# A change to a kernel

A Trainium2 kernel in Tile for eight cores. Each change is traced through the code before it is run; then its result is given, and at the end why.

## The inputs

From the reference program:

~~~python
kernel_name = 'mk_conv_preact_d2_conv_nhwc96_ab3936'
~~~

The reference program's inputs, by name, type and shape, before any split over the cores:

~~~text
x: bfloat16 [16, 64, 64, 96]
L0_conv_W1: bfloat16 [384, 96]
L0_conv_b1: bfloat16 [384]
L0_conv_W2: bfloat16 [96, 384]
L0_conv_b2: bfloat16 [96]
L0_conv_coef: bfloat16 [384, 3]
L1_conv_W_in: bfloat16 [384, 96]
L1_conv_conv_w: bfloat16 [192, 3]
L1_conv_conv_b: bfloat16 [192]
L1_conv_W_x: bfloat16 [38, 192]
L1_conv_W_dt: bfloat16 [192, 6]
L1_conv_b_dt: bfloat16 [192]
L1_conv_A_log: bfloat16 [192, 16]
L1_conv_D: bfloat16 [192]
L1_conv_W_out: bfloat16 [96, 192]
~~~

## The kernel

This version passes the check below.

~~~python
import numpy as np
import concourse.bass as bass
import concourse.tile as tile
from concourse import mybir
BF = mybir.dt.bfloat16
F32 = mybir.dt.float32
AF = mybir.ActivationFunctionType
OP = mybir.AluOpType
H = W = 64
C = 96
L = H * W
HID = 384
NH, NW = 97, 98
NWH = NW // 2
DI, NS, DTR = 192, 16, 6
KP = 512
NCH = L // (2 * KP)
WCOL = L // 2 + 4
def input_shard_spec():
    return {"x": (("core_a", "core_b", "hbm"), None, None, None)}
def _up(n):
    k = np.arange(-32, 33)
    a = 2 * np.pi * (np.arange(n)[:, None] / n - np.arange(64)[None, :] / 64)
    return np.cos(a[:, :, None] * k).sum(-1) / 64
def _down(n):
    k = np.arange(-32, 33)
    r = np.where(np.abs(k) == 32, 0.5, 1.0)
    a = 2 * np.pi * (np.arange(64)[:, None] / 64 - np.arange(n)[None, :] / n)
    return (np.cos(a[:, :, None] * k) * r).sum(-1) / n
def _tables():
    cols, parts = {}, []
    def put(name, a):
        t = np.zeros((128, a.shape[1]), np.float32)
        t[: a.shape[0]] = a
        cols[name] = (sum(p.shape[1] for p in parts), a.shape[1])
        parts.append(t)
    p = np.arange(128)
    put("ident", np.eye(128))
    put("uw", _up(NW).T)
    uh = _up(NH).T
    put("uh0", np.concatenate([uh, 0 * uh]))
    put("uh1", np.concatenate([0 * uh, uh]))
    put("dh", _down(NH).T)
    put("dw", _down(NW).T)
    s8 = np.zeros((128, 248))
    s8[:, 120:128] = np.arange(8)[None, :] == p[:, None] // 16
    put("s8", s8)
    put("eighth", np.full((128, 128), 0.125))
    return np.concatenate(parts, 1).astype(np.float32), cols
def kernel(tc, ins, outs):
    nc = tc.nc
    V, S, G, PE, SP = nc.vector, nc.scalar, nc.gpsimd, nc.tensor, nc.sync
    tab, cols = _tables()
    tabd = nc.inline_tensor(tab)
    gm = np.kron(np.eye(32), np.full((3, 3), 1.0 / 3)).astype(np.float32)
    gmd = nc.inline_tensor(gm)
    from contextlib import ExitStack
    with ExitStack() as es:
        const = es.enter_context(tc.sbuf_pool(name="const", bufs=1))
        big = es.enter_context(tc.sbuf_pool(name="big", bufs=1))
        wk = es.enter_context(tc.sbuf_pool(name="wk", bufs=2))
        ps = es.enter_context(tc.psum_pool(name="ps", bufs=1))
        dram = es.enter_context(tc.tile_pool(name="dram", bufs=1, space=bass.MemoryType.DRAM))
        nbuf = {"A": 2, "B": 2, "Y": 2, "M": 2}
        def bank(tag, name="bk"):
            return ps.tile([128, 512], F32, name=name + tag, tag=tag, bufs=nbuf[tag])
        class Cyc:
            def __init__(self, tags):
                self.tags, self.i = tags, 0
            def __call__(self):
                self.i += 1
                return bank(self.tags[self.i % len(self.tags)])
        xws = {}
        def load_x(b):
            t = big.tile([64, 64, C], BF, name="xw%d" % b, tag="Y")
            for q in range(4):
                SP.dma_start(out=t[:, q * 16 : (q + 1) * 16, :], in_=ins["x"][b, q * 16 : (q + 1) * 16].rearrange("h w c -> w h c"))
            xws[b] = t
        load_x(0)
        tb = const.tile([128, tab.shape[1]], BF, name="tb")
        G.dma_start(out=tb[:], in_=tabd[:, :])
        gmt = const.tile([C, C], F32, name="gmt")
        SP.dma_start(out=gmt[:], in_=gmd[:, :])
        def T(name):
            o, n = cols[name]
            return tb[:, o : o + n]
        ident = T("ident")
        raw = big.tile([128, 2, WCOL], BF, name="raw", tag="dl1_1")
        rawf = raw[:].rearrange("p a b -> p (a b)")
        used = [0]
        def ld(parts, dims, src, eng=None, p0=0):
            n = int(np.prod(dims))
            v = rawf[p0 : p0 + parts, used[0] : used[0] + n]
            used[0] += n
            if len(dims) > 1:
                v = v.rearrange("p (a b) -> p a b", b=dims[-1])
            (eng or SP).dma_start(out=v, in_=src)
            return v
        def tmp(parts, dims):
            n = int(np.prod(dims))
            v = rawf[0:parts, used[0] : used[0] + n]
            used[0] += n
            return v.rearrange("p (a b) -> p a b", b=dims[-1]) if len(dims) > 1 else v
        coef = ld(128, [3, 3], ins["L0_conv_coef"].rearrange("(t p) c -> p t c", p=128), S)
        W1 = ld(128, [3, C], ins["L0_conv_W1"].rearrange("(t p) c -> p t c", p=128), S)
        W2 = ld(C, [HID], ins["L0_conv_W2"][:, :], S)
        b1c = ld(128, [3], ins["L0_conv_b1"].rearrange("(t p) -> p t", p=128), S)
        b1r = const.tile([C + 1, HID], BF, name="b1r")
        S.dma_start(out=b1r[C : C + 1, :], in_=ins["L0_conv_b1"][None, :])
        b2c = ld(C, [1], ins["L0_conv_b2"][:, None], S)
        Win = ld(96, [4, C], ins["L1_conv_W_in"].rearrange("(t p) c -> p t c", p=96))
        cw = ld(96, [2, 3], ins["L1_conv_conv_w"].rearrange("(t p) c -> p t c", p=96))
        Wx = ld(38, [DI], ins["L1_conv_W_x"][:, :])
        Wdt = ld(96, [2, DTR], ins["L1_conv_W_dt"].rearrange("(t p) c -> p t c", p=96))
        Wout = ld(C, [DI], ins["L1_conv_W_out"][:, :])
        def ldvec(name, src, n):
            t = const.tile([128, 2, n], BF, name=name + "b")
            SP.dma_start(out=t[:, 0, :], in_=src[0:128])
            SP.dma_start(out=t[0:64, 1, :], in_=src[128:192])
            SP.dma_start(out=t[64:128, 1, :], in_=src[128:192])
            f = const.tile([128, 2, n], F32, name=name)
            V.tensor_copy(f[:], t[:])
            return f
        convb = ldvec("convb", ins["L1_conv_conv_b"][:, None], 1)
        bdt = ldvec("bdt", ins["L1_conv_b_dt"][:, None], 1)
        Dv = ldvec("Dv", ins["L1_conv_D"][:, None], 1)
        Al = ldvec("Al", ins["L1_conv_A_log"], NS)
        cyc = Cyc(["M", "A", "M", "A", "A", "B"])
        def tr(out, in_, n_in, scale=None):
            t = cyc()
            f = in_.shape[-1]
            PE.matmul(t[0:f, 0:n_in], in_, ident[0:n_in, 0:n_in], start=True, stop=True)
            V.tensor_copy(out, t[0:f, 0:n_in])
        coff = const.tile([128, 3, 3], F32, name="coff")
        V.tensor_copy(coff[:], coef[:])
        b1f = const.tile([128, 3], F32, name="b1f")
        V.tensor_copy(b1f[:], b1c[:])
        b2f = const.tile([C, 1], F32, name="b2f")
        V.tensor_copy(b2f[:], b2c[:])
        w1T = const.tile([C, HID], BF, name="w1T")
        w2T = tmp(128, [3, C])
        w2c1 = tmp(128, [3, C])
        w2c2 = const.tile([128, 3, C], BF, name="w2c2")
        for t in range(3):
            tr(w1T[:, t * 128 : (t + 1) * 128], W1[:, t, :], 128)
            tr(w2T[:, t, :], W2[:, t * 128 : (t + 1) * 128], C)
            V.tensor_scalar(w2c1[:, t, :], w2T[:, t, :], coff[:, t, 1:2], None, OP.mult)
            V.tensor_scalar(w2c2[:, t, :], w2T[:, t, :], coff[:, t, 2:3], None, OP.mult)
        v0 = const.tile([128, 3], BF, name="v0")
        v0f = const.tile([128, 3], F32, name="v0f")
        V.tensor_tensor(v0f[:], coff[:, :, 1], b1f[:], OP.mult)
        V.tensor_tensor(v0[:], v0f[:], coff[:, :, 0], OP.add)
        pm = cyc()
        for t in range(3):
            PE.matmul(pm[0:C, 0:C], W1[:, t, :], w2c1[:, t, :], start=(t == 0), stop=(t == 2))
        Mt = const.tile([C, C], BF, name="Mt")
        V.tensor_copy(Mt[:], pm[0:C, 0:C])
        pm = cyc()
        for t in range(3):
            PE.matmul(pm[0:C, 0:1], w2T[:, t, :], v0[:, t : t + 1], start=(t == 0), stop=(t == 2))
        cst0 = const.tile([C, 1], F32, name="cst0")
        V.tensor_tensor(cst0[:], pm[0:C, 0:1], b2f[:], OP.add)
        mhalf = const.tile([C, 1], F32, name="mhalf")
        V.memset(mhalf[:], -0.5)
        def group_norm(st, b, tag):
            mv = wk.tile([C, 2], F32, name="mv")
            V.bn_aggr(mv[:], st[:])
            m2 = wk.tile([C, 2], F32, name="m2")
            V.tensor_copy(m2[:, 0:1], mv[:, 0:1])
            V.scalar_tensor_tensor(m2[:, 1:2], mv[:, 0:1], mv[:, 0:1], mv[:, 1:2], OP.mult, OP.add)
            yield
            pg = bank("M")
            PE.matmul(pg[0:C, 0:2], gmt[:], m2[:], start=True, stop=True)
            g = wk.tile([C, 2], F32, name="gg")
            S.copy(g[:], pg[0:C, 0:2])
            yield
            va = wk.tile([C, 2], F32, name="va")
            V.tensor_tensor(va[:, 0:1], g[:, 0:1], g[:, 0:1], OP.mult)
            V.tensor_tensor(va[:, 1:2], g[:, 1:2], va[:, 0:1], OP.subtract)
            ad = big.tile([C, 2], F32, name="ad%s%d" % (tag, b))
            V.tensor_scalar(va[:, 0:1], va[:, 1:2], 1e-5, None, OP.add)
            yield
            G.tensor_tensor(ad[:, 0:1], va[:, 0:1], mhalf[:], OP.pow)
            yield
            V.scalar_tensor_tensor(ad[:, 1:2], g[:, 0:1], -1.0, ad[:, 0:1], OP.mult, OP.mult)
            return ad
        x1s, xns = {}, {}
        def evac(i, out, in_):
            if i % 2 == 0:
                S.copy(out, in_)
            else:
                V.tensor_copy(out, in_)
        zts = []
        for i in range(2):
            z = big.tile([C + 1, 5 * NH], BF, name="zt%d" % i)
            G.memset(z[C : C + 1, :], 1.0)
            zts.append(z)
        def stage0(b, bk, both_ev):
            ev = (lambda i, o, n: evac(i, o, n)) if both_ev else (lambda i, o, n: S.copy(o, n))
            xT = big.tile([C, L], BF, name="xT", tag="xT")
            xwT = big.tile([64, C, H], BF, name="xwT%d" % b, tag="xP")
            st = wk.tile([C, 8, 6], F32, name="st")
            for q in range(8):
                if b not in xws:
                    load_x(b)
                xw = xws[b]
                if q % 2 == 0:
                    ev(q // 2, xwT[:, :, q * 8 : q * 8 + 16], xw[:, q * 8 : q * 8 + 16, :].rearrange("p h c -> p c h"))
                t = bk()
                for h in range(8):
                    PE.matmul(t[0:C, h * 64 : (h + 1) * 64], xw[:, q * 8 + h, :], ident[0:64, 0:64], start=True, stop=True)
                ev(q, xT[:, q * 512 : (q + 1) * 512], t[0:C, :])
                yield
                V.bn_stats(st[:, q, :], xT[:, q * 512 : (q + 1) * 512])
            Y = big.tile([128, NWH, C], BF, name="Y", tag="Y")
            uw = T("uw")
            for c0 in range(0, C, 10):
                n = min(10, C - c0)
                t = bk()
                for c in range(c0, c0 + n):
                    for hf in range(2):
                        PE.matmul(t[64 * hf : 64 * hf + 64, (c - c0) * NWH : (c - c0 + 1) * NWH], xwT[:, c, :], uw[0:64, hf * NWH : (hf + 1) * NWH], start=True, stop=True)
                ev(c0 // 10, Y[:, :, c0 : c0 + n], t[:, 0 : n * NWH].rearrange("p (c w) -> p w c", w=NWH))
                yield
            ad = yield from group_norm(st, b, "g")
            w1s = big.tile([C + 1, HID], BF, name="w1s%d" % b)
            V.tensor_scalar(w1s[0:C, :], w1T[:], ad[:, 0:1], None, OP.mult)
            db = wk.tile([C, 1], BF, name="db")
            V.tensor_copy(db[:], ad[:, 1:2])
            yield
            t = bk()
            PE.matmul(t[96:97, 0:HID], db[:], w1T[:], start=True, stop=True)
            V.tensor_tensor(w1s[C : C + 1, :], t[96:97, 0:HID], b1r[C : C + 1, :], OP.add)
            Ms = big.tile([C, C], BF, name="Ms%d" % b)
            V.tensor_scalar(Ms[:], Mt[:], ad[:, 0:1], None, OP.mult)
            t = bk()
            PE.matmul(t[0:C, 0:1], Mt[:], db[:], start=True, stop=True)
            cst = big.tile([C, 1], F32, name="cst%d" % b)
            V.tensor_tensor(cst[:], t[0:C, 0:1], cst0[:], OP.add)
            yield
            P = big.tile([NH, C, NW], BF, name="P", tag="xP")
            uh = [T("uh0"), T("uh1")]
            jobs = [(hf, i0) for hf in range(2) for i0 in range(0, NWH, 5)]
            zs, sqs = {}, {}
            def up(j):
                hf, i0 = jobs[j]
                n = min(5, NWH - i0)
                t = bk()
                for i in range(n):
                    PE.matmul(t[0:C, i * NH : (i + 1) * NH], Y[:, i0 + i, :], uh[hf], start=True, stop=True)
                Z = zts[j % 2]
                ev(1, Z[0:C, 0 : n * NH], t[0:C, 0 : n * NH])
            def one(j):
                n = min(5, NWH - jobs[j][1])
                sqs[j] = sq = wk.tile([128, 3, 5 * NH], BF, name="sq")
                for ht in range(3):
                    t = bk()
                    PE.matmul(t[:, 0 : n * NH], w1s[:, ht * 128 : (ht + 1) * 128], zts[j % 2][:, 0 : n * NH], start=True, stop=True)
                    S.activation(sq[:, ht, 0 : n * NH], t[:, 0 : n * NH], AF.Square)
                    yield
            def two(j):
                hf, i0 = jobs[j]
                n = min(5, NWH - i0)
                sq = sqs.pop(j)
                t = bk()
                for i in range(n):
                    for ht in range(3):
                        PE.matmul(t[0:NH, i * C : (i + 1) * C], sq[:, ht, i * NH : (i + 1) * NH], w2c2[:, ht, :], start=(ht == 0), stop=(ht == 2))
                w0 = hf * NWH + i0
                ev(1, P[:, :, w0 : w0 + n], t[0:NH, 0 : n * C].rearrange("p (w c) -> p c w", c=C))
            for j in range(len(jobs) + 2):
                if j < len(jobs):
                    up(j)
                    yield
                if 1 <= j <= len(jobs):
                    yield from one(j - 1)
                if j >= 2:
                    two(j - 2)
                    yield
            R = big.tile([NW, H, C], BF, name="R", tag="Y")
            dh = T("dh")
            for c0 in range(0, C, 8):
                t = bk()
                for c in range(8):
                    PE.matmul(t[0:NW, c * 64 : (c + 1) * 64], P[:, c0 + c, :], dh[0:NH, :], start=True, stop=True)
                ev(c0 // 8, R[:, :, c0 : c0 + 8], t[0:NW, :].rearrange("p (c h) -> p h c", h=H))
                yield
            x1 = big.tile([C, L + 8], BF, name="x1_%d" % b)
            st = wk.tile([C, 8, 6], F32, name="st")
            dw = T("dw")
            for q in range(8):
                t = bk()
                sl = slice(q * 512, (q + 1) * 512)
                PE.matmul(t[0:C, :], ident[0:C, 0:C], xT[:, sl], start=True, stop=False)
                PE.matmul(t[0:C, :], Ms[:], xT[:, sl], start=False, stop=False)
                for h in range(8):
                    PE.matmul(t[0:C, h * 64 : (h + 1) * 64], R[:, q * 8 + h, :], dw[0:NW, :], start=False, stop=(h == 7))
                S.activation(x1[:, sl], t[0:C, :], AF.Identity, bias=cst[:])
                yield
                V.bn_stats(st[:, q, :], x1[:, sl])
            V.tensor_copy(x1[:, L : L + 1], x1[:, 0:1])
            ad = yield from group_norm(st, b, "h")
            xn = big.tile([C, L + 2], BF, name="xn", tag="xT")
            V.memset(xn[:, 0:2], 0.0)
            for q in range(2):
                V.tensor_scalar(xn[:, 2 + q * L // 2 : 2 + (q + 1) * L // 2], x1[:, q * L // 2 : (q + 1) * L // 2], ad[:, 0:1], ad[:, 1:2], OP.mult, OP.add)
                if q == 0:
                    yield
            x1s[b], xns[b] = x1, xn
            yield
        wide = Cyc(["M", "A", "B", "M", "A", "Y", "B", "Y"])
        narrow = Cyc(["M"])
        s8 = T("s8")
        s0 = stage0(0, wide, True)
        for _ in range(19):
            next(s0)
        cwf = const.tile([96, 2, 3], F32, name="cwf")
        V.tensor_copy(cwf[:], cw[:])
        WcT = const.tile([C, 3, 320], BF, name="WcT")
        WzT = const.tile([C, 320], BF, name="WzT")
        for w in (WcT[:, :, 128:192], WcT[:, :, 256:320], WzT[:, 128:192], WzT[:, 256:320]):
            G.memset(w, 0.0)
        def w2(w, ph):
            return w[:, 192 - 64 * ph : 320 - 64 * ph]
        def trw(w, t, in_):
            if t == 0:
                tr(w[:, 0:96], in_, 96)
            else:
                x_ = cyc()
                PE.matmul(x_[0:96, 0:96], in_, ident[0:96, 0:96], start=True, stop=True)
                V.tensor_copy(w[:, 96:128], x_[0:96, 0:32])
                V.tensor_copy(w[:, 192:256], x_[0:96, 32:96])
        for t in range(2):
            for k in range(3):
                wsc = wk.tile([96, C], BF, name="wsc")
                V.tensor_scalar(wsc[:], Win[:, t, :], cwf[:, t, k : k + 1], None, OP.mult)
                trw(WcT[:, k, :], t, wsc[:])
            trw(WzT, t, Win[:, 2 + t, :])
        WdtT = tmp(DTR, [DI])
        for t in range(2):
            tr(WdtT[:, t * 96 : (t + 1) * 96], Wdt[:, t, :], 96)
        def both(out, lhs_of, rhs):
            n = rhs.shape[-1]
            t = cyc()
            PE.matmul(t[:, 0:n], lhs_of(0, 128), rhs, start=True, stop=True)
            V.tensor_copy(out[:, 0, :], t[:, 0:n])
            t = cyc()
            PE.matmul(t[0:64, 0:n], lhs_of(128, 192), rhs, start=True, stop=True)
            PE.matmul(t[64:128, 0:n], lhs_of(128, 192), rhs, start=True, stop=True)
            V.tensor_copy(out[:, 1, :], t[:, 0:n])
        Wd = const.tile([128, 2, 320], BF, name="Wd")
        V.memset(Wd[:], 0.0)
        both(Wd[:, :, 0:128], lambda a, b: Wx[0:DTR, a:b], WdtT[:, 0:128])
        both(Wd[:, :, 192:256], lambda a, b: Wx[0:DTR, a:b], WdtT[:, 128:192])
        def phases(src, n, name):
            t = const.tile([128, 2, n], BF, name=name)
            V.memset(t[:], 0.0)
            for ph in range(2):
                r = slice(64 * ph, 64 * ph + 64)
                V.tensor_copy(t[r, ph, :], src[r, 1, :])
            return t
        WdP = phases(Wd, 320, "WdP")
        WxT = const.tile([128, 2, 38], BF, name="WxT")
        both(WxT, lambda a, b: Wx[:, a:b], ident[0:38, 0:38])
        WoT = const.tile([128, 2, C], BF, name="WoT")
        both(WoT, lambda a, b: Wout[:, a:b], ident[0:C, 0:C])
        WoP = phases(WoT, C, "WoP")
        WB = const.tile([128, 2, 128], BF, name="WB")
        WC = const.tile([128, 2, 128], BF, name="WC")
        for i, (dst, o) in enumerate(((WB, DTR), (WC, DTR + NS))):
            for h in range(2):
                V.tensor_copy(dst[:, h, :].rearrange("p (a n) -> p a n", n=NS), WxT[:, h, None, o : o + NS].to_broadcast([128, 8, NS]))
        WBP, WCP = phases(WB, 128, "WBP"), phases(WC, 128, "WCP")
        Ae = const.tile([128, 2, NS], F32, name="Ae")
        S.activation(Ae[:], Al[:], AF.Exp)
        Aneg = const.tile([128, 2, NS], BF, name="Aneg")
        V.tensor_scalar(Aneg[:], Ae[:], -1.0, None, OP.mult)
        selA = const.tile([128, 2, 128, NS], BF, name="selA")
        for h in range(2):
            V.tensor_tensor(selA[:, h], ident[:, :, None].to_broadcast([128, 128, NS]), Aneg[:, h, None, :].to_broadcast([128, 128, NS]), OP.mult)
        selP = const.tile([128, 64, NS], BF, name="selP")
        V.tensor_tensor(selP[:], selA[:, 1, 0:64], selA[:, 1, 64:128], OP.add)
        dD = const.tile([128, 2, 128], BF, name="dD")
        for h in range(2):
            V.tensor_scalar(dD[:, h, :], ident, Dv[:, h, 0:1], None, OP.mult)
        for _ in s0:
            pass
        mam = {}
        chain = [None]
        manual = [False]
        ublast = [None]
        def prelude(b, bk, bk3):
            xn = xns[b]
            a1 = {n: big.tile([128, 2, WCOL], BF, name=n + "1_%d" % b) for n in ("xc", "dl")}
            a2 = {n: big.tile([128, WCOL], BF, name=n + "2_%d" % b) for n in ("xc", "dl")}
            mam[b] = (a1, a2)
            for n in ("xc", "dl"):
                V.memset(a1[n][:, :, 0:2], 0.0)
                V.memset(a2[n][:, 0:2], 0.0)
            def off(ph, c):
                return (c * KP + 1) if ph == 0 else (c * KP + 2)
            def mv(ph, c, k):
                s = 2 * c * KP + ph + k
                return xn[:, s : s + 2 * KP - 1 : 2]
            def grouped(acts, mm):
                if manual[0]:
                    for f in acts:
                        f()
                    return
                after = mm
                with tc.high_priority():
                    for f in acts:
                        a_ = f()
                        if after is mm:
                            tc.add_manual_dep(a_.ins, mm.ins.name, mybir.DependencyInfo(mybir.DependencyClass.Sync, mybir.DependencyReason.DATA), reason="one table load")
                            after = chain[0]
                        if after is not None:
                            tc.add_manual_dep(a_.ins, after.ins.name, mybir.DependencyInfo(mybir.DependencyClass.NoSync, mybir.DependencyReason.DATA), reason="one table load")
                        after = a_
                chain[0] = after
            def act(dst, src, fn, bias):
                return lambda: S.activation(dst, src, fn, **({"bias": bias} if bias is not None else {}))
            def acts_of(n, fn, c, t, t2, bias):
                r = []
                for ph in range(2):
                    o = off(ph, c)
                    r.append(act(a1[n][:, ph, o : o + KP], t[ph][:, :], fn, bias[:, 0, :] if bias is not None else None))
                for ph in range(2):
                    o = off(ph, c)
                    q = slice(64 * ph, 64 * ph + 64)
                    r.append(act(a2[n][q, o : o + KP], t2[q, :], fn, bias[q, 1, :] if bias is not None else None))
                return r
            def silu(n, wts, bias, c):
                k_ = len(wts)
                t = []
                for ph in range(2):
                    t.append(bk())
                    for i, (w, k) in enumerate(wts):
                        PE.matmul(t[ph][:, :], w[:, 0:128], mv(ph, c, k), start=(i == 0), stop=(i == k_ - 1))
                    yield "hold"
                t2 = bk3()
                for i, (w, k) in enumerate(wts):
                    for ph in range(2):
                        mm = PE.matmul(t2[:, :], w2(w, ph), mv(ph, c, k), start=(i == 0 and ph == 0), stop=(i == k_ - 1 and ph == 1))
                grouped(acts_of(n, AF.Silu, c, t, t2, bias), mm)
                yield
            def wrap(n):
                V.tensor_copy(a1[n][:, 0, L // 2 + 1 : L // 2 + 2], a1[n][:, 0, 1:2])
                V.tensor_copy(a2[n][0:64, L // 2 + 1 : L // 2 + 2], a2[n][0:64, 1:2])
            def xc(c):
                yield from silu("xc", [(WcT[:, k, :], k) for k in range(3)], convb, c)
                if c == 0:
                    wrap("xc")
            def z(c):
                yield from silu("z", [(WzT[:, :], 2)], None, c)
                if c == 0:
                    wrap("z")
            def dl(c):
                t = []
                for ph in range(2):
                    t.append(bk())
                    o = off(ph, c)
                    PE.matmul(t[ph][:, :], Wd[:, 0, 0:128], a1["xc"][:, ph, o : o + KP], start=True, stop=False)
                    PE.matmul(t[ph][:, :], WdP[:, ph, 0:128], a2["xc"][:, c * KP + 1 + ph : c * KP + 1 + ph + KP], start=False, stop=True)
                    yield "hold"
                t2 = bk3()
                for ph in range(2):
                    o = off(ph, c)
                    PE.matmul(t2[:, :], w2(Wd[:, 0, :], ph), a1["xc"][:, ph, o : o + KP], start=(ph == 0), stop=False)
                    mm = PE.matmul(t2[:, :], w2(WdP[:, ph, :], ph), a2["xc"][:, c * KP + 1 + ph : c * KP + 1 + ph + KP], start=False, stop=(ph == 1))
                grouped(acts_of("dl", AF.Softplus, c, t, t2, bdt), mm)
                yield
                if c == 0:
                    wrap("dl")
            return {"xc": xc, "dl": dl, "z": z}
        dir2s = [big.tile([128, KP], BF, name="dir2_%d" % i) for i in range(2)]
        for t in dir2s:
            G.memset(t[64:128, :], 0.0)
        hcs = {b: big.tile([128, 24], F32, name="hc%d" % b) for b in range(2)}
        preps = {}
        usl, uul = slice(2, KP + 2), slice(1, KP + 1)
        def spans(c):
            k0 = c * KP
            return k0, slice(k0 + 2, k0 + 2 + KP), slice(k0 + 1, k0 + 1 + KP)
        def prep(b, c):
            a1, a2 = mam[b]
            k0, sh, un = spans(c)
            def bc(Wt, WtP, ph, sl):
                t = bank("M")
                PE.matmul(t[:, :], Wt[:, 0, :], a1["xc"][:, ph, sl], start=True, stop=False)
                PE.matmul(t[:, :], WtP[:, ph, :], a2["xc"][:, sl], start=False, stop=True)
                return t
            u1 = wk.tile([128, 2, KP + 2], BF, name="u1")
            u2 = wk.tile([128, KP + 2], BF, name="u2")
            sl = slice(k0, k0 + KP + 2)
            V.tensor_tensor(u1[:], a1["dl"][:, :, sl], a1["xc"][:, :, sl], OP.mult)
            yield
            Bt = wk.tile([128, 2, KP], BF, name="Bt")
            Ct = wk.tile([128, 2, KP], BF, name="Ct")
            S.copy(Bt[:, 0, :], bc(WB, WBP, 0, un)[:, :])
            yield
            S.copy(Bt[:, 1, :], bc(WB, WBP, 1, sh)[:, :])
            V.tensor_tensor(u2[:], a2["dl"][:, sl], a2["xc"][:, sl], OP.mult)
            yield
            S.copy(Ct[:, 0, :], bc(WC, WCP, 0, sh)[:, :])
            yield
            S.copy(Ct[:, 1, :], bc(WC, WCP, 1, sh)[:, :])
            dp1 = wk.tile([128, KP], BF, name="dp1")
            V.tensor_tensor(dp1[:], a1["dl"][:, 0, un], a1["dl"][:, 1, sh], OP.add)
            yield
            cb = wk.tile([128, KP], BF, name="cb", bufs=1)
            V.tensor_tensor(cb[:], Ct[:, 0, :], bc(WB, WBP, 0, sh)[:, :], OP.mult)
            if c == NCH - 1:
                V.memset(Ct[:, 0, KP - 1 : KP], 0.0)
            dp2 = wk.tile([128, KP], BF, name="dp2")
            S.copy(dp2[0:64, :], a2["dl"][0:64, un])
            S.copy(dp2[64:128, :], a2["dl"][64:128, sh])
            yield
            pS = bank("M")
            PE.matmul(pS[:, :], T("eighth"), cb[:], start=True, stop=True)
            dir1 = wk.tile([128, KP], BF, name="dir1")
            dir2 = dir2s[c % 2]
            V.tensor_tensor(dir1[:], u1[:, 0, usl], pS[:, :], OP.mult)
            V.tensor_tensor(dir2[0:64, :], u2[0:64, usl], pS[0:64, :], OP.mult)
            preps[b, c] = (u1, u2, dp1, dp2, Bt, Ct, dir1, dir2)
            yield
        groups = [(b, c, g) for b in range(2) for c in range(NCH) for g in range(24)]
        NG = len(groups)
        gs = {}
        ygs = {}
        def at(i):
            b, c, gg = groups[i]
            a1, a2 = mam[b]
            k0, sh, un = spans(c)
            u1, u2, dp1, dp2, Bt, Ct, dir1, dir2 = preps[b, c]
            o = {"b": b, "c": c, "gg": gg, "Bt": Bt, "Ct": Ct}
            if gg < 16:
                g = gg
                o["lE"] = o["lO"] = o["lS"] = selA[:, 0, 8 * g : 8 * g + 8].rearrange("p d n -> p (d n)")
                o["mS"] = dp1
                o["mE"], o["mO"] = a1["dl"][:, 0, sh], a1["dl"][:, 1, sh]
                o["uE"], o["uO"] = u1[8 * g : 8 * g + 8, 0, :], u1[8 * g : 8 * g + 8, 1, :]
            else:
                g = gg - 16
                o["lE"] = selA[:, 1, 8 * g : 8 * g + 8].rearrange("p d n -> p (d n)")
                o["lO"] = selA[:, 1, 64 + 8 * g : 72 + 8 * g].rearrange("p d n -> p (d n)")
                o["lS"], o["mS"] = selP[:, 8 * g : 8 * g + 8].rearrange("p d n -> p (d n)"), dp2
                o["mE"] = o["mO"] = a2["dl"][:, sh]
                o["uE"], o["uO"] = u2[8 * g : 8 * g + 8, :], u2[64 + 8 * g : 72 + 8 * g, :]
            return o
        def f_load(i):
            o = gs[i] = at(i)
            ub = o["ub"] = wk.tile([128, 2, KP], BF, name="ub", bufs=3)
            SP.dma_start(out=ub[:, 0, :], in_=o["uE"][:, None, uul].to_broadcast([8, 16, KP]))
            ublast[0] = SP.dma_start(out=ub[:, 1, :], in_=o["uO"][:, None, usl].to_broadcast([8, 16, KP]))
        def f_exp(i):
            o = gs[i]
            for n, l, mv_, dt in (("aE", "lE", o["mE"], BF), ("aO", "lO", o["mO"], BF), ("aS", "lS", o["mS"][:], F32)):
                t = bank("A")
                PE.matmul(t[:, :], o[l], mv_, start=True, stop=True)
                o[n] = wk.tile([128, KP], dt, name=n)
                S.activation(o[n][:], t[:, :], AF.Exp)
        def f_bb(i):
            o = gs[i]
            o["bb"] = wk.tile([128, 2, KP], BF, name="bb")
            V.tensor_tensor(o["bb"][:], o["ub"][:], o["Bt"][:], OP.mult)
        def f_m(i):
            o = gs[i]
            o["m"] = wk.tile([128, KP], BF, name="m")
            V.tensor_tensor(o["m"][:], o["aO"][:], o["bb"][:, 0, :], OP.mult)
        def f_pB(i):
            o = gs[i]
            o["pB"] = bank("B")
            PE.matmul(o["pB"][:, :], ident, o["bb"][:, 1, :], start=True, stop=False)
            PE.matmul(o["pB"][:, :], ident, o["m"][:], start=False, stop=True)
        def f_scan(i):
            o = gs[i]
            o["hh"] = wk.tile([128, KP], BF, name="hh")
            hc = hcs[o["b"]]
            gg = o["gg"]
            V.tensor_tensor_scan(o["hh"][:], o["aS"][:], o["pB"][:, :], 0.0 if o["c"] == 0 else hc[:, gg : gg + 1], OP.mult, OP.add)
        def f_q1(i):
            o = gs[i]
            gg = o["gg"]
            if o["c"] < NCH - 1:
                G.tensor_copy(hcs[o["b"]][:, gg : gg + 1], o["hh"][:, KP - 1 : KP])
            o["q1"] = wk.tile([128, KP], BF, name="q1")
            G.tensor_tensor(o["q1"][:], o["Ct"][:, 1, :], o["hh"][:], OP.mult)
        def f_ca(i):
            o = gs[i]
            o["ca"] = wk.tile([128, KP], BF, name="ca")
            G.tensor_tensor(o["ca"][:], o["Ct"][:, 0, :], o["aE"][:], OP.mult)
        def f_q0(i):
            o = gs[i]
            o["q0"] = wk.tile([128, KP], BF, name="q0")
            V.tensor_tensor(o["q0"][:], o["ca"][:], o["hh"][:], OP.mult)
        pYs = {}
        def f_y(i):
            o = gs.pop(i)
            b, c, gg = groups[i]
            a1, a2 = mam[b]
            k0, sh, un = spans(c)
            dir1, dir2 = preps[b, c][6:8]
            if gg == 0:
                pY = pYs[b, c, 0] = [bank("Y"), bank("Y")]
                PE.matmul(pY[0][:, :], dD[:, 0, :], a1["xc"][:, 0, sh], start=True, stop=False, skip_group_check=True)
                PE.matmul(pY[0][:, :], ident, dir1[:], start=False, stop=False, skip_group_check=True)
                PE.matmul(pY[1][:, :], dD[:, 0, :], a1["xc"][:, 1, sh], start=True, stop=False, skip_group_check=True)
            elif gg == 16:
                pY = pYs[b, c, 1] = [bank("Y")]
                PE.matmul(pY[0][:, :], dD[:, 1, :], a2["xc"][:, sh], start=True, stop=False, skip_group_check=True)
                PE.matmul(pY[0][:, :], ident, dir2[:], start=False, stop=False, skip_group_check=True)
            if gg < 16:
                yE, yO = pYs[b, c, 0]
                iE = iO = gg
            else:
                yE = yO = pYs[b, c, 1][0]
                iE, iO = gg - 16, gg - 8
            last = gg in (15, 23)
            PE.matmul(yE[:, :], s8[:, 120 - 8 * iE : 248 - 8 * iE], o["q0"][:], start=False, stop=last and gg == 15, skip_group_check=True)
            PE.matmul(yO[:, :], s8[:, 120 - 8 * iO : 248 - 8 * iO], o["q1"][:], start=False, stop=last, skip_group_check=True)
        def gate(b, c, part):
            a1, a2 = mam[b]
            k0, sh, un = spans(c)
            pY = pYs.pop((b, c, part))
            if part == 0:
                yg1 = wk.tile([128, 2, KP], BF, name="yg1", bufs=1)
                for ph in range(2):
                    V.tensor_tensor(yg1[:, ph, :], pY[ph][:, :], a1["z"][:, ph, sh], OP.mult)
                ygs[b, c] = [yg1]
            else:
                yg2 = wk.tile([128, KP], BF, name="yg2", bufs=1)
                V.tensor_tensor(yg2[:], pY[0][:, :], a2["z"][:, sh], OP.mult)
                ygs[b, c].append(yg2)
        def proj(b, c):
            x1 = x1s[b]
            k0, sh, un = spans(c)
            yg1, yg2 = ygs.pop((b, c))
            ob = wk.tile([128, 8, C], BF, name="ob")
            obv = ob[:].rearrange("p (q two) c -> p q two c", two=2)
            for ph in (1, 0):
                t = bank("M")
                for q in range(4):
                    o = t[:, q * C : (q + 1) * C]
                    x0 = 2 * k0 + 2 + 2 * q - ph
                    PE.matmul(o, yg1[:, ph, q::4], WoT[:, 0, :], start=True, stop=False)
                    PE.matmul(o, yg2[:, q::4], WoP[:, ph, :], start=False, stop=False)
                    PE.matmul(o, x1[:, x0 : x0 + 1017 : 8], ident[0:C, 0:C], start=False, stop=True)
                S.copy(obv[:, :, 1 - ph, :], t[:, 0 : 4 * C].rearrange("p (q c) -> p q c", c=C))
                yield
            gather(b, c, ob)
            yield
        out_flat = outs[0].rearrange("(r two) h w c -> r two (h w c)", two=2)
        stores = []
        def gather(b, c, ob):
            t0 = 2 * c * KP + 1
            n = 8 * C
            final = b == 1 and c == NCH - 1
            if final:
                every = big.tile([128, 8, n], BF, name="every", tag="xP")
                pat = "R p f -> S p R f"
                slot = lambda r: every[:, r, :]
            else:
                every = dram.tile([8, 128, n], BF, name="every%d_%d" % (b, c))
                pat = "R p f -> S R p f"
                slot = lambda r: every[r]
            with tc.collective(replica_groups=[list(range(8))], shared_outs=[every[:]], sems=1) as cc:
                (recv,) = cc.sems
                cc.remote_dma_broadcast_einops(every[:], ob[:].rearrange("p i c -> p (i c)"), remote_sem=recv, repeat=pat)
                cc.wait_inc(recv, 16, acquire=[every[:]])
            def store(r):
                if c < NCH - 1:
                    d = SP.dma_start(out=out_flat[r, b, t0 * C : (t0 + 2 * KP) * C].rearrange("(p f) -> p f", p=128), in_=slot(r))
                else:
                    d = SP.dma_start(out=out_flat[r, b, t0 * C : t0 * C + 127 * n].rearrange("(p f) -> p f", p=127), in_=slot(r)[0:127])
                    SP.dma_start(out=out_flat[r : r + 1, b, t0 * C + 127 * n : L * C], in_=slot(r)[127:128, 0 : 7 * C])
                    SP.dma_start(out=out_flat[r : r + 1, b, 0:C], in_=slot(r)[127:128, 7 * C : n])
                tc.add_manual_dep(d.ins, ublast[0].ins.name, mybir.DependencyInfo(mybir.DependencyClass.NoSync, mybir.DependencyReason.DATA), reason="spread the stores")
            def last():
                SP.dma_start(out=out_flat[:, b, t0 * C : t0 * C + 127 * n].rearrange("r (p f) -> p r f", p=127), in_=every[0:127])
                S.dma_start(out=out_flat[:, b, t0 * C + 127 * n : L * C][None], in_=every[127:128, :, 0 : 7 * C])
                S.dma_start(out=out_flat[:, b, 0:C][None], in_=every[127:128, :, 7 * C : n])
            if final:
                last()
            else:
                stores.append([5])
                for r in range(8):
                    stores.extend([(store, r), [1]])
        def step_store():
            if stores:
                if isinstance(stores[0], list):
                    stores[0][0] -= 1
                    if stores[0][0] == 0:
                        stores.pop(0)
                else:
                    f, r = stores.pop(0)
                    f(r)
        tags3 = lambda: bank("A")
        def run(gen):
            for _ in gen:
                pass
        def zalloc(b):
            a1, a2 = mam[b]
            a1["z"] = big.tile([128, 2, WCOL], BF, name="z1_%d" % b, tag="z1")
            a2["z"] = big.tile([128, WCOL], BF, name="z2_%d" % b, tag="z2")
        mk = prelude(0, wide, wide)
        for n in ("xc", "dl"):
            for c in range(NCH):
                run(mk[n](c))
        zalloc(0)
        for c in range(NCH):
            run(mk["z"](c))
        run(prep(0, 0))
        mk1 = {}
        def first():
            yield from stage0(1, narrow, False)
            mk1.update(prelude(1, narrow, tags3))
            for n, c in (("xc", 0), ("xc", 1), ("xc", 2), ("dl", 0), ("dl", 1)):
                yield from mk1[n](c)
            yield from prep(1, 0)
        def second():
            yield from mk1["xc"](3)
            yield from mk1["dl"](2)
            yield from prep(1, 1)
            zalloc(1)
            yield from mk1["z"](0)
            yield from mk1["z"](1)
            yield from mk1["dl"](3)
        urgent = []
        for c in range(1, NCH):
            urgent.append((24 * c - 16, lambda c=c: prep(0, c)))
        urgent.append((NG // 2 + 30, lambda: mk1["z"](2)))
        urgent.append((NG // 2 + 34, lambda: prep(1, 2)))
        urgent.append((NG // 2 + 50, lambda: mk1["z"](3)))
        urgent.append((NG // 2 + 58, lambda: prep(1, 3)))
        NP = 8 + 10 + 7 + 20 * 5 + 12 + 8 + 7 + 15 + 7
        bg = [first(), NP, 0]
        active = []
        held = [None]
        def one_step(gen):
            try:
                held[0] = gen if next(gen) == "hold" else None
                return True
            except StopIteration:
                held[0] = None
                return False
        def fillers(i):
            budget = 1
            if i == NG // 2:
                assert bg[0] is None, "the second batch is late"
                bg[:] = [second(), 32, 0]
            for s_, g in [u for u in urgent if u[0] <= i]:
                urgent.remove((s_, g))
                active.append(g())
            if i < NG // 2:
                want = bg[1] * (i + 1) / 86
            else:
                want = 2 * (i - NG // 2)
            n_bg = 0
            while bg[0] is not None and bg[2] < want and (held[0] is None or held[0] is bg[0]):
                bg[2] += 1
                if not one_step(bg[0]):
                    bg[0] = None
            if active and (held[0] is None or held[0] is active[0]):
                if not one_step(active[0]):
                    active.pop(0)
        ET = mybir.EngineType
        manual[0] = True
        ok = lambda i: 0 <= i < NG
        with tc.manual_schedule(engines={ET.PE, ET.Activation, ET.DVE, ET.Pool}):
            for i in range(-4, NG + 3):
                if ok(i + 4):
                    f_load(i + 4)
                if ok(i + 2):
                    f_exp(i + 2)
                if ok(i):
                    f_scan(i)
                p = i - 2
                if ok(p) and groups[p][2] in (15, 23):
                    b, c, gg = groups[p]
                    gate(b, c, 0 if gg == 15 else 1)
                    if gg == 23:
                        active.insert(0 if held[0] is None else 1, proj(b, c))
                if ok(i):
                    f_q1(i)
                if ok(i + 1):
                    f_m(i + 1)
                    f_ca(i + 1)
                if i >= 0:
                    fillers(i)
                if ok(i + 1):
                    f_pB(i + 1)
                if ok(i - 1):
                    f_y(i - 1)
                if ok(i + 2):
                    f_bb(i + 2)
                if ok(i):
                    f_q0(i)
                step_store()
            while active:
                if not one_step(active[0]):
                    active.pop(0)
        while stores:
            step_store()
~~~

## The check

Each version is built for the chip and then run in the instruction-level simulator with its race detector on. The run must end, and the outputs must be finite and agree with the reference within bounds. A version can fail by a data race, a semaphore race, a deadlock, NaN or inf, wrong values, a read of memory that it has not written, or a refusal by the build. The simulator fills memory that was never written with NaN and refuses most reads of bytes that still belong to an earlier tile. Tile gives a tile its slot at its first write; tiles of one tag take their slots in the order in which the code first writes them, while other ready work may be reordered; a deadlock over slots is found when the kernel is built. The race detector takes semaphore waits and drains, with what follows from them, as order. Queue order serves between TensorE's matmuls and transposes, except in the row-tile case below; on another engine it does not order a compute instruction's write after an earlier compute instruction's read, whatever the distance. It also counts as data races, when nothing orders them, two engines on one PSUM bank and 32-partition quadrant, reads included; two matmuls from different row tiles of one tiling mode into one bank and quadrant; and two Pool instructions in which different Q7 cores both read or both write the same 16 partitions, the cores being counted from each operand's start partition. A wait on an engine's compute instruction covers its earlier compute instructions. Most reads of SBUF or PSUM bytes last written under another tensor's name are refused, padding included.

## Change 1, to the kernel above

~~~diff
--- before.py
+++ after.py
@@ -375,11 +375,18 @@
         S.activation(Ae[:], Al[:], AF.Exp)
         Aneg = const.tile([128, 2, NS], BF, name="Aneg")
         V.tensor_scalar(Aneg[:], Ae[:], -1.0, None, OP.mult)
-        selA = const.tile([128, 2, 128, NS], BF, name="selA")
-        for h in range(2):
-            V.tensor_tensor(selA[:, h], ident[:, :, None].to_broadcast([128, 128, NS]), Aneg[:, h, None, :].to_broadcast([128, 128, NS]), OP.mult)
+        selA = const.tile([128, 128, NS], BF, name="selA")
+        V.tensor_tensor(selA[:], ident[:, :, None].to_broadcast([128, 128, NS]), Aneg[:, 0, None, :].to_broadcast([128, 128, NS]), OP.mult)
+        two_i = wk.tile([128, 64], BF, name="two_i", bufs=1)
+        V.tensor_tensor(two_i[:], ident[:, 0:64], ident[:, 64:128], OP.add)
         selP = const.tile([128, 64, NS], BF, name="selP")
-        V.tensor_tensor(selP[:], selA[:, 1, 0:64], selA[:, 1, 64:128], OP.add)
+        V.tensor_tensor(selP[:], two_i[:, :, None].to_broadcast([128, 64, NS]), Aneg[:, 1, None, :].to_broadcast([128, 64, NS]), OP.mult)
+        Ag = const.tile([128, 24], BF, name="Ag")
+        SP.dma_start(out=Ag[:], in_=ins["L1_conv_A_log"].rearrange("(g d) n -> (d n) g", d=8))
+        Agf = const.tile([128, 24], F32, name="Agf")
+        S.activation(Agf[:], Ag[:], AF.Exp)
+        Acol = const.tile([128, 24], F32, name="Acol")
+        V.tensor_scalar(Acol[:], Agf[:], -1.0, None, OP.mult)
         dD = const.tile([128, 2, 128], BF, name="dD")
         for h in range(2):
             V.tensor_scalar(dD[:, h, :], ident, Dv[:, h, 0:1], None, OP.mult)
@@ -443,7 +450,7 @@
                     for ph in range(2):
                         mm = PE.matmul(t2[:, :], w2(w, ph), mv(ph, c, k), start=(i == 0 and ph == 0), stop=(i == k_ - 1 and ph == 1))
                 grouped(acts_of(n, AF.Silu, c, t, t2, bias), mm)
-                yield
+                yield "cool"
             def wrap(n):
                 V.tensor_copy(a1[n][:, 0, L // 2 + 1 : L // 2 + 2], a1[n][:, 0, 1:2])
                 V.tensor_copy(a2[n][0:64, L // 2 + 1 : L // 2 + 2], a2[n][0:64, 1:2])
@@ -469,7 +476,7 @@
                     PE.matmul(t2[:, :], w2(Wd[:, 0, :], ph), a1["xc"][:, ph, o : o + KP], start=(ph == 0), stop=False)
                     mm = PE.matmul(t2[:, :], w2(WdP[:, ph, :], ph), a2["xc"][:, c * KP + 1 + ph : c * KP + 1 + ph + KP], start=False, stop=(ph == 1))
                 grouped(acts_of("dl", AF.Softplus, c, t, t2, bdt), mm)
-                yield
+                yield "cool"
                 if c == 0:
                     wrap("dl")
             return {"xc": xc, "dl": dl, "z": z}
@@ -493,7 +500,8 @@
             u1 = wk.tile([128, 2, KP + 2], BF, name="u1")
             u2 = wk.tile([128, KP + 2], BF, name="u2")
             sl = slice(k0, k0 + KP + 2)
-            V.tensor_tensor(u1[:], a1["dl"][:, :, sl], a1["xc"][:, :, sl], OP.mult)
+            V.tensor_tensor(u1[:, 0, :], a1["dl"][:, 0, sl], a1["xc"][:, 0, sl], OP.mult)
+            V.tensor_tensor(u1[:, 1, 1 : KP + 1], a1["dl"][:, 1, sh], a1["xc"][:, 1, sh], OP.mult)
             yield
             Bt = wk.tile([128, 2, KP], BF, name="Bt")
             Ct = wk.tile([128, 2, KP], BF, name="Ct")
@@ -518,7 +526,7 @@
             yield
             pS = bank("M")
             PE.matmul(pS[:, :], T("eighth"), cb[:], start=True, stop=True)
-            dir1 = wk.tile([128, KP], BF, name="dir1")
+            dir1 = wk.tile([128, KP], BF, name="dir1", bufs=1)
             dir2 = dir2s[c % 2]
             V.tensor_tensor(dir1[:], u1[:, 0, usl], pS[:, :], OP.mult)
             V.tensor_tensor(dir2[0:64, :], u2[0:64, usl], pS[0:64, :], OP.mult)
@@ -535,39 +543,52 @@
             u1, u2, dp1, dp2, Bt, Ct, dir1, dir2 = preps[b, c]
             o = {"b": b, "c": c, "gg": gg, "Bt": Bt, "Ct": Ct}
             if gg < 16:
-                g = gg
-                o["lE"] = o["lO"] = o["lS"] = selA[:, 0, 8 * g : 8 * g + 8].rearrange("p d n -> p (d n)")
+                r = slice(8 * gg, 8 * gg + 8)
+                o["lS"] = selA[:, r].rearrange("p d n -> p (d n)")
                 o["mS"] = dp1
-                o["mE"], o["mO"] = a1["dl"][:, 0, sh], a1["dl"][:, 1, sh]
-                o["uE"], o["uO"] = u1[8 * g : 8 * g + 8, 0, :], u1[8 * g : 8 * g + 8, 1, :]
+                o["u"] = [(u1[r, :, 1 : KP + 1], 2)]
+                o["d"] = [(a1["dl"][r, :, sh], 2)]
             else:
                 g = gg - 16
-                o["lE"] = selA[:, 1, 8 * g : 8 * g + 8].rearrange("p d n -> p (d n)")
-                o["lO"] = selA[:, 1, 64 + 8 * g : 72 + 8 * g].rearrange("p d n -> p (d n)")
-                o["lS"], o["mS"] = selP[:, 8 * g : 8 * g + 8].rearrange("p d n -> p (d n)"), dp2
-                o["mE"] = o["mO"] = a2["dl"][:, sh]
-                o["uE"], o["uO"] = u2[8 * g : 8 * g + 8, :], u2[64 + 8 * g : 72 + 8 * g, :]
+                r, r2 = slice(8 * g, 8 * g + 8), slice(64 + 8 * g, 72 + 8 * g)
+                o["lS"], o["mS"] = selP[:, r].rearrange("p d n -> p (d n)"), dp2
+                o["u"] = [(u2[r, uul], 1), (u2[r2, usl], 1)]
+                o["d"] = [(a2["dl"][r, sh], 1), (a2["dl"][r2, sh], 1)]
             return o
-        def f_load(i):
+        def bcast(t, parts):
+            for k, (src, n) in enumerate(parts):
+                if n == 2:
+                    d = SP.dma_start(out=t[:], in_=src[:, None, :, :].to_broadcast([8, 16, 2, KP]))
+                else:
+                    d = SP.dma_start(out=t[:, k, :], in_=src[:, None, :].to_broadcast([8, 16, KP]))
+            return d
+        def f_loadd(i):
             o = gs[i] = at(i)
-            ub = o["ub"] = wk.tile([128, 2, KP], BF, name="ub", bufs=3)
-            SP.dma_start(out=ub[:, 0, :], in_=o["uE"][:, None, uul].to_broadcast([8, 16, KP]))
-            ublast[0] = SP.dma_start(out=ub[:, 1, :], in_=o["uO"][:, None, usl].to_broadcast([8, 16, KP]))
+            o["db"] = wk.tile([128, 2, KP], BF, name="dbc", bufs=3)
+            bcast(o["db"], o["d"])
+        def f_loadu(i):
+            o = gs[i]
+            o["ub"] = wk.tile([128, 2, KP], BF, name="ub", bufs=3)
+            ublast[0] = bcast(o["ub"], o["u"])
         def f_exp(i):
             o = gs[i]
-            for n, l, mv_, dt in (("aE", "lE", o["mE"], BF), ("aO", "lO", o["mO"], BF), ("aS", "lS", o["mS"][:], F32)):
-                t = bank("A")
-                PE.matmul(t[:, :], o[l], mv_, start=True, stop=True)
-                o[n] = wk.tile([128, KP], dt, name=n)
-                S.activation(o[n][:], t[:, :], AF.Exp)
+            t = o["tS"] = bank("A")
+            PE.matmul(t[:, :], o["lS"], o["mS"][:], start=True, stop=True)
+            ab = wk.tile([128, 2, KP], BF, name="ab", bufs=3)
+            S.activation(ab[:], o["db"][:], AF.Exp, scale=Acol[:, o["gg"] : o["gg"] + 1])
+            o["aE"], o["aO"] = ab[:, 0, :], ab[:, 1, :]
+        def f_expS(i):
+            o = gs[i]
+            o["aS"] = wk.tile([128, KP], F32, name="aS")
+            S.activation(o["aS"][:], o.pop("tS")[:, :], AF.Exp)
         def f_bb(i):
             o = gs[i]
             o["bb"] = wk.tile([128, 2, KP], BF, name="bb")
             V.tensor_tensor(o["bb"][:], o["ub"][:], o["Bt"][:], OP.mult)
         def f_m(i):
             o = gs[i]
-            o["m"] = wk.tile([128, KP], BF, name="m")
-            V.tensor_tensor(o["m"][:], o["aO"][:], o["bb"][:, 0, :], OP.mult)
+            o["m"] = wk.tile([128, KP], BF, name="m", bufs=1)
+            V.tensor_tensor(o["m"][:], o["aO"], o["bb"][:, 0, :], OP.mult)
         def f_pB(i):
             o = gs[i]
             o["pB"] = bank("B")
@@ -589,7 +610,7 @@
         def f_ca(i):
             o = gs[i]
             o["ca"] = wk.tile([128, KP], BF, name="ca")
-            G.tensor_tensor(o["ca"][:], o["Ct"][:, 0, :], o["aE"][:], OP.mult)
+            G.tensor_tensor(o["ca"][:], o["Ct"][:, 0, :], o["aE"], OP.mult)
         def f_q0(i):
             o = gs[i]
             o["q0"] = wk.tile([128, KP], BF, name="q0")
@@ -636,7 +657,7 @@
             x1 = x1s[b]
             k0, sh, un = spans(c)
             yg1, yg2 = ygs.pop((b, c))
-            ob = wk.tile([128, 8, C], BF, name="ob")
+            ob = wk.tile([128, 8, C], BF, name="ob", bufs=1)
             obv = ob[:].rearrange("p (q two) c -> p q two c", two=2)
             for ph in (1, 0):
                 t = bank("M")
@@ -737,9 +758,13 @@
         bg = [first(), NP, 0]
         active = []
         held = [None]
+        cool = [0]
         def one_step(gen):
             try:
-                held[0] = gen if next(gen) == "hold" else None
+                r = next(gen)
+                held[0] = gen if r == "hold" else None
+                if r == "cool":
+                    cool[0] = 2
                 return True
             except StopIteration:
                 held[0] = None
@@ -753,28 +778,34 @@
                 urgent.remove((s_, g))
                 active.append(g())
             if i < NG // 2:
-                want = bg[1] * (i + 1) / 86
+                want = bg[1] * (i + 1) / 80
             else:
                 want = 2 * (i - NG // 2)
-            n_bg = 0
-            while bg[0] is not None and bg[2] < want and (held[0] is None or held[0] is bg[0]):
+            if cool[0]:
+                cool[0] -= 1
+                return
+            while bg[0] is not None and bg[2] < want and not cool[0] and (held[0] is None or held[0] is bg[0]):
                 bg[2] += 1
                 if not one_step(bg[0]):
                     bg[0] = None
-            if active and (held[0] is None or held[0] is active[0]):
+            if active and not cool[0] and (held[0] is None or held[0] is active[0]):
                 if not one_step(active[0]):
                     active.pop(0)
         ET = mybir.EngineType
         manual[0] = True
         ok = lambda i: 0 <= i < NG
         with tc.manual_schedule(engines={ET.PE, ET.Activation, ET.DVE, ET.Pool}):
-            for i in range(-4, NG + 3):
+            for i in range(-5, NG + 3):
+                if ok(i + 5):
+                    f_loadd(i + 5)
                 if ok(i + 4):
-                    f_load(i + 4)
-                if ok(i + 2):
-                    f_exp(i + 2)
+                    f_loadu(i + 4)
+                if ok(i + 3):
+                    f_exp(i + 3)
                 if ok(i):
                     f_scan(i)
+                if ok(i + 2):
+                    f_expS(i + 2)
                 p = i - 2
                 if ok(p) and groups[p][2] in (15, 23):
                     b, c, gg = groups[p]
~~~

### Trace

1. The diff, hunk by hunk.
   - Constants: `selA` loses its second half. `two_i` (wk, one slot), a new `selP`, `Ag`, `Agf` and `Acol` are added.
   - `silu` and `dl`: the last `yield` becomes `yield "cool"`.
   - `prep`: `u1` is written by two instructions, the second only at columns 1 to KP. `dir1` gets `bufs=1`.
   - Group functions: `f_load` splits into `f_loadd` (tag `dbc`, 3 slots) and `f_loadu`. `f_exp` writes `ab` (3 slots) from SBUF and leaves bank tag "A" in `tS` for `f_expS`. `m` gets one slot.
   - `f_ca` takes `o["aE"]` as a view, and `ob` gets `bufs=1`.
   - `one_step` and `fillers`: a `cool` counter is added and the divisor goes from 86 to 80.
   - Main loop: it starts at -5, with loads at i+5 and i+4, `f_exp(i + 3)`, and `f_expS(i + 2)` after `f_scan(i)`.

2. Constants. `"(g d) n -> (d n) g"` on [192, 16] gives partition d*16+n with stride 1 and column g with stride 128. That is the order of `to_broadcast([8, 16, KP])`. `two_i[p, j]` is 1 at p=j and p=64+j; multiplied by `Aneg[:, 1]`, it equals the sum of the two removed `selA` slices. `Acol[:, gg:gg+1]` is a [128,1] per-partition scale, an operand form that the Trainium skill's ScalarE page describes for ACTIVATE. All 24 columns are written before use. The values agree.

3. `u1`. Are columns 0 and KP+1 of phase 1 read unwritten? The reads are `u1[r, :, 1 : KP + 1]` and `u1[:, 0, usl]`. Phase 0 is written whole. Phase 1 columns 1 to KP hold the products at `sh`, the same data that the old `usl` slice took. No unwritten byte is read.

4. Space, in bytes per partition. Growth: `dbc` 6144, `ab` 6144, small tiles about 384. Loss: `aE` and `aO` 4096, `selA` 4096, `dir1` 1024, `m` 1024, `ob` 1536. Net is about +896. Adding the old pools with 32-byte rounding gives const about 24256, big about 123872, wk about 63360, so 211488. The new total is about 212384 against about 208 KiB. Tight, but it fits by this sum.

5. Slots of the group tiles. `dbc` of group j is written at i=j-5 and read at j-3, and its slot is wanted at j-2. `ab` is written at j-3 and last read by `f_m` and `f_ca` at j-1; its reuse is at j. `aS` of j+2 is written at iteration j after `f_scan(j)`. Two "A" banks hold `tS(i+2)` and `tS(i+3)`, and `f_expS(i+2)` frees one before a filler takes a third. `m` of j is written at j-1 and read by `f_pB(j)` in the same iteration. These rotations close in program order.

6. First half of the fillers. Does `first()` finish by i=96? Its yields are 150 in `stage0`, 15 in the five silu/dl steps and 7 in `prep`, with the end at step 173. The want is 174*(i+1)/80. Step 153 (the first "cool") falls at i=69. Two iterations return, then i=72 reaches 156, i=75 reaches 159, i=78 reaches 162, i=81 reaches 165, and i=84 runs to 173. The assertion at 96 holds. `preps[1, 0]` is needed by `f_loadd(96)` at i=91 and exists.

7. `active` in that stretch. `proj(0, 2)` is inserted at i=73 (p=71). It is shut out by `cool` until i=84 and then runs from i=84. The next writer of `yg1` is `gate(0, 3, 0)` at i=89. It finishes ahead, with a few iterations to spare. The same question is sharper in the second half.

8. Second half. At i=96 `bg[:] = [second(), 32, 0]` and the want is 2*(i-96). At i=97 (p=95) `gate(0, 3, 1)` runs and `proj(0, 3)` is inserted into `active`. The steps of `second()` are xc(3) 1-3, dl(2) 4-6, prep(1,1) 7-13, z(0) 14-16, z(1) 17-19, dl(3) 20-22, end 23.
   - i=97, want 2: steps 1 and 2, both "hold". `held[0]` is `bg[0]`, so `active` is barred.
   - i=98, want 4: step 3, "cool", `cool[0] = 2`. `active` is barred by `not cool[0]`.
   - i=99, 100: `cool[0] -= 1` and `return`, before the `active` lines.
   - i=101, want 10: steps 4, 5, 6, cool. 102 and 103 return.
   - i=104, want 16: steps 7 to 16. Step 16 is z(0)'s "cool". 105 and 106 return.
   - i=107, want 22: steps 17 to 19, cool. 108 and 109 return.
   - i=110, want 28: steps 20 to 22, cool. 111 and 112 return.
   - i=113: step 23 ends `second()`; only now does `active` take its first step of `proj(0, 3)`.
   So every working iteration ends in hold or cool, and `proj(0, 3)` does not move for sixteen iterations.

9. Who needs it earlier? `yg1 = wk.tile([128, 2, KP], BF, name="yg1", bufs=1)` has one slot. `gate(1, 0, 0)` is called when p=96+15=111, that is at the top of i=113, before `fillers(113)`. Its DVE write needs the slot of `yg1` of (0, 3), released only after all of its readers: the matmuls in both `ph` steps of `proj(0, 3)`. Those are issued at i=113 (`ph`=1) and i=114 (`ph`=0).

10. Can the gate simply wait until they run? The block is `tc.manual_schedule(engines={ET.PE, ET.Activation, ET.DVE, ET.Pool})`, so each queue keeps the code's order. DVE at i=113: the gate, then `f_m(114)`. PE at i=113: `proj` step 1, then `f_pB(114)`, whose second matmul reads `o["m"]`. PE at i=114: `proj` step 2. Thus the gate waits for `proj` step 2, that step stands behind `f_pB(114)`, which waits for `f_m(114)`, which stands behind the gate. The cycle is closed and depends on no timing.

11. Did the earlier code avoid it? Without `cool`, i=99 runs steps 5 and 6; step 6 leaves `held` None, so `proj(0, 3)` starts at i=99 and both `ph` steps are issued well before 113. The starvation is therefore new with `cool`.

12. Remaining places. `dir1` with one slot: (0,1) is written near i=14, after `f_y(0)` at i=1 has read (0,0); closed. `ob` with one slot only delays the next `proj` copies. The loads, scales and values hold. The certain fault is the slot cycle on `yg1`, found when the kernel is built. The forecast is a deadlock.

Verdict before the run: it deadlocks (chance of passing: 6 in 100).

### Result

The version deadlocked.

~~~text
concourse.bass_interp.DeadlockException: Deadlock detected!
Tile yg1_6921 (needed by I-6922, InstTensorTensor from kernel.py::650) is waiting for a slot of tag 'yg1' (without tag= or offset=, a tile's tag is its name) of pool 'wk' (bufs=1); all of that tag's slots are held by yg1_6106.
Tile ub_6961 (needed by I-6962, InstDMACopy from kernel.py::563) is waiting for a slot of tag 'ub' (without tag= or offset=, a tile's tag is its name) of pool 'wk' (bufs=3); all of that tag's slots are held by ub_6850, ub_6880, ub_6910.
Tile ab_6966 (needed by I-6967, InstActivation from kernel.py::578) is waiting for a slot of tag 'ab' (without tag= or offset=, a tile's tag is its name) of pool 'wk' (bufs=3); all of that tag's slots are held by ab_6855, ab_6885, ab_6915.
Tile dbc_7002 (needed by I-7003, InstDMACopy from kernel.py::561) is waiting for a slot of tag 'dbc' (without tag= or offset=, a tile's tag is its name) of pool 'wk' (bufs=3); all of that tag's slots are held by dbc_6877, dbc_6907, dbc_6958.
If the tiles on a line above must be live at the same time, raise bufs= for their tag or give some of them another tag.
Core 0, ins I-6923, InstTensorTensor from kernel.py::650 deadlocked waiting for instruction I-6922, InstTensorTensor from kernel.py::650 to start in instruction I-6923
Core 0, ins I-6928, InstTensorTensor from kernel.py::591 deadlocked waiting for instruction I-6923, InstTensorTensor from kernel.py::650 to start in instruction I-6928
Core 0, ins I-6948, InstMatmult from kernel.py::596 deadlocked waiting for instruction I-6928, InstTensorTensor from kernel.py::591 to complete in instruction I-6948
Core 0, ins I-6950, InstMatmult from kernel.py::632 deadlocked waiting for instruction I-6948, InstMatmult from kernel.py::596 to start in instruction I-6950
Core 0, ins I-6951, InstMatmult from kernel.py::633 deadlocked waiting for instruction I-6950, InstMatmult from kernel.py::632 to start in instruction I-6951
[cut]
~~~

## Trying a fix

Steps 8 to 10 found this fault. `yg1_6921`, wanted by I-6922, finds the only slot held by `yg1_6106`; I-6928 (line 591, `f_m`) stands behind the gate and I-6948 (line 596, `f_pB`) waits for it. The repair must issue both `ph` steps of `proj(0, 3)` before i=113; the cooled iterations can.

~~~diff
--- before.py
+++ after.py
@@ -784,4 +784,6 @@
             if cool[0]:
                 cool[0] -= 1
+                if active and held[0] is None and not one_step(active[0]):
+                    active.pop(0)
                 return
             while bg[0] is not None and bg[2] < want and not cool[0] and (held[0] is None or held[0] is bg[0]):
~~~

`proj(0, 3)` now issues its `ph` steps at i=99 and i=100, before the gate at i=113; `proj(0, 2)` moves from i=84 to i=73 and i=74. The background steps keep their iterations, and no tile grows. Stepping only when `held[0]` is None protects the "M" banks. What stays open is what the deadlock hid: the single `ob` slot beside the broadcasts, races and the values. These look sound, so a pass is likely. Chance of passing: 84 in 100.

The patched version was refused by the build.

~~~text
ValueError: Unable to balance aps with more than 3 dims for APs dbc_1837 and dl1_0_1602 with shapes [128, 2, 1, 512] and [8, 16, 2, 512]; aps [[1024, 128], [512, 2], [1, 1], [1, 512]] and [[4104, 8], [0, 16], [2052, 2], [1, 512]]
Generated at kernel.py:561
ant_traceback:   File "test.py", line 546, in test_kernel
_ret = kernel(tc, ins, outs)
File "kernel.py", line 802, in kernel
f_loadd(i + 5)
File "kernel.py", line 568, in f_loadd
bcast(o["db"], o["d"])
File "kernel.py", line 561, in bcast
d = SP.dma_start(out=t[:], in_=src[:, None, :, :].to_broadcast([8, 16, 2, KP]))
I-1838:  SP DMACopy wait:S[Activation_88]>=110 wait:S[DMAHW1_88]>=64 out=[sym_ap(dbc_1837)] in=[sym_ap(dl1_0_1602)] queue=qSPDynamicHW mode=Copy oob_is_err=True cce_op=AluOpType.bypass single_packet=False ant_dge_precooked=False  update:S[DMAHW1_88]+=16 layer=timed_kernel
~~~

### A second try, on top of the first

The first fault is gone: the build now reaches a refusal which that deadlock hid. At line 561 the destination `dbc_1837` has shape [128, 2, 1, 512] and the source `dl1_0_1602` [8, 16, 2, 512], with steps 4104, 0, 2052 and 1. The destination's 128 partitions must split into 8 and 16; with 2 phases and 512 columns that makes four dims, and the message allows three. The line `in_=src[:, None, :, :].to_broadcast([8, 16, 2, KP])` set it off. The source's steps 4104 and 0 cannot merge, so one repair is one transfer per phase, 8 by 16 by 512, as the removed `f_load` had. `u1`, with steps 1028, 0, 514 and 1, goes through the same line, so mending it in `bcast` cures both; step 12 passed the loads too soon.

~~~diff
--- before.py
+++ after.py
@@ -559,5 +559,6 @@
             for k, (src, n) in enumerate(parts):
                 if n == 2:
-                    d = SP.dma_start(out=t[:], in_=src[:, None, :, :].to_broadcast([8, 16, 2, KP]))
+                    for ph in range(2):
+                        d = SP.dma_start(out=t[:, ph, :], in_=src[:, ph, None, :].to_broadcast([8, 16, KP]))
                 else:
                     d = SP.dma_start(out=t[:, k, :], in_=src[:, None, :].to_broadcast([8, 16, KP]))
~~~

Each transfer now has three dims, the form that the accepted kernel used, and the two together fill the same bytes of `dbc` or `ub`. `ublast[0]` still takes the last one. No tile or slot is added, so the slot order holds. The new cost is one more transfer per broadcast in groups 0 to 15, each to be waited for. The simulator has not yet judged races or values, so some doubt remains. Chance of passing: 82 in 100.

The patched version passed the check.

The pass confirms both hunks together: the deadlock and the refusal are gone, and the pool space, values and race report suit the check (the patched version was not run on a chip). The first hunk alone was refused by the build; the second was not run alone. The first try's word "must" was too strict: both `ph` steps written at i=113 behind the gate, but ahead of `f_pB(114)` on PE, would break the cycle as well. The patch cures both faults. It gives up the full pause for `active` work in cooled iterations and the single two-phase transfer. Stepping `active` ahead of the background work in `fillers` would be another place.

## Why change 1 failed

The deciding rule comes from the code and the check's slot rule: a tag with `bufs=1` passes on its slot only after its last reader, and `manual_schedule` keeps the written order on PE and DVE. So neither reading step of `proj` may stand on PE behind a matmul that waits for DVE work behind the next gate. With `cool`, the second one stood behind `f_pB(114)`, which waits for `f_m(114)`; writing both steps before the gate is one way to keep the rule. The kernel before change 1 also has `bufs=1`; there `active` got its turn from i=99.

The second fault has its own rule, given by the build's message: a transfer's two access patterns must balance in at most three dims. The old `f_load` kept to it with one DMA per phase.

On a chip. The build stops while the instructions are being ordered, so no program exists and nothing reaches a chip.

The trace in hindsight. The forecast of a deadlock was right. Steps 8 to 10 decided it: the 23 steps of `second()`, the sixteen iterations 97 to 112 without a step of `proj(0, 3)`, and the gate at i=113 ahead of both reading steps. The pass of the patched version settles for the check the tight space of step 4, the values of `Ag` and `Acol` in step 2, and the narrower `u1` of step 3, all kept there unaltered. The words "The loads, scales and values hold" in step 12 were false for the loads: the two-phase DMA in `bcast` needed four dims. Step 12 named no second fault, and the deadlock hid this one until the first try.

To carry over. When a pause or priority is added to a generator scheduler inside a manually ordered block, step the queue by hand and check that no delayed consumer of a single-slot tile stands on its queue behind an instruction that waits, directly or through others, for the next writer of that tile or for work queued behind it. Issuing the consumer before that writer is a simple way to be safe. When two transfers are merged into one, count the dims that both access patterns need once they are split alike.
